# A change to a kernel

A Trainium2 kernel in raw Bass. Each change is traced through the code before it is run; then its result is given, and at the end why.

## The inputs

From the reference program:

~~~python
kernel_name = 'mk_adaln_d1_jaxref_r8_efa4a6'
~~~

The reference program's inputs, by name, type and shape:

~~~text
L0_attn_x: float32 [2, 1024, 256]
L0_attn_g_norm: float32 [256]
L0_attn_Wq: float32 [256, 2048]
L0_attn_Wkv: float32 [256, 256]
L0_attn_Wout: float32 [2048, 256]
L0_attn_g_out: float32 [256]
L0_ffn_router_w: float32 [8, 256]
L0_ffn_w1: float32 [8, 352, 256]
L0_ffn_w2: float32 [8, 256, 176]
L0_c: float32 [2, 256]
L0_wmod: float32 [256, 1536]
~~~

## The kernel

This version passes the check below. Parts that the changes do not touch are left out, as marked.

~~~python
from contextlib import ExitStack
import numpy as np
import concourse.bass as bass
from concourse import mybir
P = 128
BANK = 512
B, N, D = 2, 1024, 256
EPS_LN = 1e-5
EPS_Q = 1e-12 / 256.0
EPS_K = 1e-12
POOL_CONSTANTS = (-0.5, 1.5, EPS_LN, EPS_K, EPS_Q)
KC = D // P
HEADS, DH = 16, 128
PAIRS = HEADS // 2
NT = N // P
CH = N // BANK
STEPS = 2 * NT
ITERS = B * PAIRS
E, TOPK, INNER = 8, 2, 176
ROWS = E * INNER
# ... lines 21 to 26 stand in the diff
F32R = mybir.dt.float32r
U32 = mybir.dt.uint32
ALU = mybir.AluOpType
ACT = mybir.ActivationFunctionType
AX = mybir.AxisListType
HI, LO = 0, 1
PASSES = ((LO, HI), (HI, HI), (HI, LO))
def shape_constants():
    select = np.zeros((P, ROWS), np.float32)
    for k in range(2 * E):
        select[k, (k % E) * INNER:(k % E + 1) * INNER] = 1.0
    not_hi = np.zeros((P, 1), np.float32)
# ... lines 39 to 45 stand in the diff
        def sb(name, shape, dt=F32, where=ctx):
            return where.enter_context(nc.sbuf_tensor(name, shape, dt))
        def sem(name):
            return ctx.enter_context(nc.semaphore(name))
        small = sb("small", [P, SMALL])
        ident = small[:, 0:P]
        experts = small[:, P + 1:SMALL]
# ... lines 53 to 60 left out
        resid = sb("resid", [P, B * NT, D])
        xT = [sb(f"xT{b}", [P, 2, KC, N], F32R) for b in range(B)]
        LNS = 4 * GROUPS
        ln_stats = sb("ln_stats", [P, LNS, GT, 6])
        ln_mv = sb("ln_mv", [P, LNS, GT, 2])
        ln_r = sb("ln_r", [P, LNS, GT])
        ln_nb = sb("ln_nb", [P, LNS, GT])
# ... lines 68 to 74 stand in the diff
        w_hi = sb("w_hi", [P, 2 * PAIRS, KC * D // 2], F32R, where=early)
# ... lines 76 to 129 stand in the diff
        pX = ctx.enter_context(nc.psum_tensor("pX", [P, BANK], F32))
# ... lines 131 to 140 stand in the diff
            "cond_exp cond_den silu_ready mod_ready mod_copied mod_done").split())
        constants_made = sem("constants_made")
        (ln_sem, stats_ready, rstd_chain, rstd_ready, normed, modulated) = map(sem, (
            "ln_sem stats_ready rstd_chain rstd_ready normed modulated").split())
        (whi_ready, wlo_ready) = map(sem, "whi_ready wlo_ready".split())
        (x_job_ready, x_bank_free) = map(sem, "x_job_ready x_bank_free".split())
        (q_copied, q_ss_ready, q_chain, q_rn_ready, qn_ready, t_hi_ready, t_lo_ready) = map(sem, (
            "q_copied q_ss_ready q_chain q_rn_ready qn_ready t_hi_ready t_lo_ready").split())
        (v_hi_ready, v_lo_ready) = map(sem, "v_hi_ready v_lo_ready".split())
        (scores_ready, phi_ready, p32_ready, plo_ready, psum_added, pv_done) = map(sem, (
            "scores_ready phi_ready p32_ready plo_ready psum_added pv_done").split())
# ... lines 152 to 171 stand in the diff
            it, s = it + s // STEPS, s % STEPS
            return 7 * (2 * it + s // NT) + max(s % NT, 1)
        def step(it, s):
            return STEPS * it + s
        def ln_first(g):
            return 2 * g
        def ln_third(g):
            return 2 * GROUPS + 2 * g
        tokens = x.rearrange("b (t p) f -> p (b t) f", p=P)
# ... lines 181 to 189 left out
        def _(sp):
            sp.dma_start(condT[:, :, :], cond).then_inc(dma_c, 16)
            for g in range(GROUPS):
# ... lines 193 to 198 stand in the diff
            sp.dma_start(wkv_raw[:, :, :], wkv.rearrange("(k p) n -> p k n", p=P)).then_inc(dma_wkv, 16)
            sp.dma_start(w_raw[:, :, :], wq.rearrange("(k p) n -> p k n", p=P)).then_inc(dma_wq, 16)
            sp.wait_ge(whi_ready, KC + 2)
            sp.wait_ge(wlo_ready, KC + 2)
# ... lines 203 to 227 left out
            def loads(it, b, first, last):
                if not (first and b == 0):
                    sp.wait_ge(y_bank_free, y_job(2 * it - 1, 4))
                load_wout(2 * it + 1, 1, woutb_in)
                if not (b == B - 1 and last):
                    sp.wait_ge(q_copied, q_job(2 + it + 1, 3))
                    if not isinstance(it, int) or it + 2 < ITERS:
# ... lines 235 to 258 stand in the diff
            sp.wait_ge(dma_out, 16 * GROUPS)
        @block.gpsimd
        def _(pool):
# ... lines 262 to 310 left out
        def _(act):
# ... lines 312 to 323 left out
            def normalise(n, src):
                act.wait_ge(rstd_ready, n + 1)
                for t in range(GT):
                    nc.scalar.activation(z[:, t, :], src[:, t, :], ACT.Identity, scale=ln_r[:, n, t:t + 1],
                                         bias=ln_nb[:, n, t:t + 1]).then_inc(normed, 1)
            def transposed_hi(i, b, c):
# ... lines 330 to 335 stand in the diff
                normalise(ln_first(g), resid[:, GT * g:GT * g + GT, :])
                normalise(ln_first(g) + 1, z)
                transposed_hi(g, g // 2, g % 2)
# ... lines 339 to 360 left out
            def t_hi(dst, bank_job):
                act.wait_ge(x_job_ready, bank_job)
                nc.scalar.copy(dst, pX[:, :]).then_inc(t_hi_ready, 1)
            def chunk(c):
                return slice(c * BANK, (c + 1) * BANK)
# ... lines 366 to 374 left out
            for c in range(CH):
                t_hi(qT[:, 0, HI, chunk(c)], 6 * B + 4 + c + 1)
            def o_hi(head, free):
                act.wait_ge(pv_done, NT * (head + 1))
# ... lines 379 to 384 stand in the diff
                    t = step(it, s)
                    act.wait_ge(scores_ready, t + 1)
                    if not (start and s < 4):
# ... lines 388 to 399 left out
                    if s in A_AT and not end:
                        c = A_AT.index(s)
                        t_hi(qT[:, 0, HI, chunk(c)], x_job(it, 6 + c))
                    if s == 0 and not start:
# ... lines 404 to 443 stand in the diff
            nc.vector.tensor_scalar(cond_e[:, :, :], cond_e[:, :, :], 1.0, None, ALU.add).then_inc(cond_den, 1)
            dve.wait_ge(cond_den, 1)
            nc.vector.reciprocal(cond_e[:, :, :], cond_e[:, :, :]).then_inc(cond_den, 1)
            dve.wait_ge(cond_den, 2)
            nc.vector.tensor_tensor(condT[:, :, :], condT[:, :, :], cond_e[:, :, :], ALU.mult).then_inc(cond_den, 1)
            dve.wait_ge(cond_den, 3)
            nc.vector.tensor_copy(silu_rows[:, :, :, :], condT[:, :, :].unsqueeze(3).broadcast_to([P, KC, B, P])).then_inc(silu_ready, 1)
            def ln(n, src, count=None):
                for t in range(GT):
                    ins = nc.vector.bn_stats(ln_stats[:, n, t, :], src[:, t, :])
                ins.then_inc(ln_sem, 1)
                dve.wait_ge(ln_sem, n + 1)
                for t in range(GT):
                    ins = nc.vector.bn_aggr(ln_mv[:, n, t, :], ln_stats[:, n, t, :])
                ins.then_inc(stats_ready, 1)
            def rows(b, which):
                return mod[:, b, which, :].unsqueeze(1).broadcast_to([P, GT, D])
            def transposed_lo(i, b, c):
                for k in range(KC):
                    dve.wait_ge(xt_hi_ready, KC * i + k + 1)
                    nc.vector.tensor_tensor(xT[b][:, LO, k, c * BANK:(c + 1) * BANK], pS[:, 0, k, :],
                                            xT[b][:, HI, k, c * BANK:(c + 1) * BANK], ALU.subtract).then_inc(xt_lo_ready, 1)
            def modulate(b, half_rows, count, normed_count):
                dve.wait_ge(normed, normed_count)
                nc.vector.tensor_tensor(z[:, :, :], z[:, :, :], rows(b, half_rows + SCALE), ALU.mult).then_inc(modulated, 1)
# ... lines 469 to 474 stand in the diff
                if g == 0:
                    dve.wait_ge(mod_copied, 2 * 3)
                    for h in (0, 3):
                        nc.vector.tensor_scalar(mod[:, :, h + SCALE, :], mod[:, :, h + SCALE, :], 1.0, None, ALU.add).then_inc(mod_done, 1)
# ... lines 479 to 506 left out
            def chunk(c):
                return slice(c * BANK, (c + 1) * BANK)
# ... lines 509 to 518 left out
            def t_lo(hi, dst, count):
                dve.wait_ge(t_hi_ready, count)
                nc.vector.tensor_tensor(dst, pX[:, :], hi, ALU.subtract).then_inc(x_bank_free, 1)
# ... lines 522 to 542 left out
            def add_head(head, k, parity, b, new):
                dve.wait_ge(y_job_ready, y_job(head, k + 1))
                dve.wait_ge(y_bank_free, y_job(head, 0))
                for i in range(2):
# ... lines 547 to 549 left out
                    if new:
                        ins = nc.vector.tensor_scalar(dst, src, rz[:, parity, t:t + 1], None, ALU.mult)
                    else:
# ... lines 553 to 558 stand in the diff
                for s in range(STEPS):
                    t, head, j = step(it, s), 2 * it + s // NT, s % NT
                    dve.wait_ge(p32_ready, t + 1)
# ... lines 562 to 589 left out
                    if s in OA_AT:
                        add_head(2 * it, OA_AT.index(s), 0, b, first)
                    if s == 0 and not start:
# ... lines 593 to 675 stand in the diff
            pe.wait_ge(dma_wmod, 16)
            for c in range(3):
                for b in range(B):
                    i = B * c + b
                    dst = pS[:, i // 2, i % 2, :] if i < 4 else pO[:, i % 2, :]
                    for k in range(KC):
                        mm = pe.matmul(dst, silu_rows[:, k, b, :], wmod_sb[:, k, c * BANK:(c + 1) * BANK], start=(k == 0), stop=(k == KC - 1))
                    mm.then_inc(mod_ready, 1)
            pe.wait_ge(dma_const, 16 * 3)
            def transpose_group(i):
                for k in range(KC):
                    if i:
                        pe.wait_ge(xt_lo_ready, KC * (i - 1) + k + 1)
                    for t in range(GT):
                        mm = pe.transpose(pS[:, 0, k, t * P:(t + 1) * P], z[:, t, k * P:(k + 1) * P], ident)
                    mm.then_inc(xt_ready, 1)
# ... lines 692 to 744 left out
            def sums(head, parity, free):
# ... lines 746 to 748 left out
                for t in range(NT):
                    mm = pe.matmul(pY[:, t:t + 1], psums[:, parity, t * P:(t + 1) * P], ones[:, :], start=True, stop=True)
                mm.then_inc(y_job_ready, 1)
            def project_out(head, k, parity, landed, count):
# ... lines 753 to 756 left out
                for i in range(2):
                    t = 2 * k + i
                    for p, (a, m) in enumerate(PASSES):
                        mm = pe.matmul(pY[:, i * D:(i + 1) * D], oT[:, a, t * P:(t + 1) * P], wout_sb[parity][:, m, :], start=(p == 0), stop=(p == 2))
# ... lines 761 to 766 stand in the diff
                for s in range(STEPS):
                    if not (end and s == STEPS - 1):
                        if not (start and s == 0):
# ... lines 770 to 794 left out
                    if s in OA_AT:
                        project_out(2 * it, OA_AT.index(s), 0, wouta_in, 16 * (it + 1))
                    if s:
# ... lines 798 to 877 stand in the diff
        "wq": np.asarray(inputs["L0_attn_Wq"]),
        "wkv": np.asarray(inputs["L0_attn_Wkv"]),
# ... lines 880 to 888 stand in the diff
    }
    nc = bacc.Bacc("TRN2", target_bir_lowering=False, num_devices=1)
    arrays, args = {}, []
# ... lines 892 to 898 left out
~~~

## The check

Each version is built for the chip and then run in the instruction-level simulator with its race detector on. The run must end, and the outputs must be finite and agree with the reference within bounds. A version can fail by a data race, a semaphore race, a deadlock, NaN or inf, wrong values, a read of memory that it has not written, or a refusal by the build. The simulator fills memory that was never written with NaN and refuses most reads of bytes that still belong to an earlier tile.

## Change 1, to the kernel above

~~~diff
--- before.py
+++ after.py
@@ -21,6 +21,7 @@
 RT = ROWS // P
 GROUPS = B * N // BANK
 GT = BANK // P
+TILE = 2 * KC * P + D
 SMALL = P + 1 + E
 SHIFT, SCALE, GATE = 0, 1, 2
 F32 = mybir.dt.float32
@@ -39,7 +40,7 @@
     not_hi[E:2 * E] = -1.0
     experts = np.tile(np.arange(E, dtype=np.float32), (P, 1))
     return np.concatenate([np.eye(P, dtype=np.float32), not_hi, experts, select], axis=1)
-def adaln_block(nc, x, g_norm, wq, wkv, wout, g_out, router, w_gate, w_up, w_down, cond, wmod,
+def adaln_block(nc, x, g_norm, wq, wkv, wout, g_out, router, experts_w, cond, wmod,
                 consts, out):
     ctx = ExitStack()
     with ctx:
@@ -68,7 +69,23 @@
         ln_t = sb("ln_t", [P, 3, GT])
         pool_c = sb("pool_c", [P, len(POOL_CONSTANTS), GT])
         z = sb("z", [P, GT, D])
-        wkv_raw = sb("wkv_raw", [P, KC, 2 * DH])
+        q_ss = sb("q_ss", [P, 4])
+        q_t = sb("q_t", [P, 3, 4])
+        q_rn = sb("q_rn", [P, 2, 4])
+        rz = sb("rz", [P, 2, NT])
+        router_raw = sb("router_raw", [P, KC, E])
+        router_sb = sb("router_sb", [P, 2, KC, E], F32R)
+        logits = sb("logits", [P, GT, E])
+        top = sb("top", [P, GT, 8])
+        top_at = sb("top_at", [P, GT, 8], U32)
+        top_f = sb("top_f", [P, GT, TOPK])
+        r_d = sb("r_d", [P, GT])
+        r_e = sb("r_e", [P, GT])
+        r_den = sb("r_den", [P, GT])
+        r_w = sb("r_w", [P, GT, TOPK])
+        r_one = sb("r_one", [P, GT, E])
+        r_two = sb("r_two", [P, GT, E])
+        route = sb("route", [P, GT, 2 * E])
         early = ExitStack()
         wmod_sb = sb("wmod_sb", [P, KC, 6 * D], where=early)
         w_raw = sb("w_raw", [P, KC, HEADS * DH], where=early)
@@ -76,54 +93,41 @@
         w_lo = sb("w_lo", [P, 2 * PAIRS, KC * D // 2], F32R, where=early)
         early.close()
         mid = ExitStack()
+        psums = sb("psums", [P, 2, N], where=mid)
+        oT = sb("oT", [P, 2, N], F32R, where=mid)
+        wout_sb = [sb(f"wout_sb{h}", [P, 2, D], F32R, where=mid) for h in range(2)]
         p32 = sb("p32", [P, 4, N], where=mid)
         phi = sb("phi", [P, 4, N], F32R, where=mid)
         plo = sb("plo", [P, 2, N], F32R, where=mid)
-        psums = sb("psums", [P, 2, N], where=mid)
-        oT = sb("oT", [P, 2, N], F32R, where=mid)
-        wout_sb = [sb(f"wout_sb{h}", [P, 2, D], F32R, where=mid) for h in range(2)]
-        kT = [sb(f"kT{b}", [P, 2, N], F32R, where=mid) for b in range(B)]
-        v = [sb(f"v{b}", [P, 2, NT, DH], F32R, where=mid) for b in range(B)]
+        kT1 = sb("kT1", [P, 2, N], F32R, where=mid)
+        v1 = sb("v1", [P, 2, NT, DH], F32R, where=mid)
         qT = sb("qT", [P, 2, 2, N], F32R, where=mid)
         qn = sb("qn", [P, NT, 2, DH], where=mid)
         q_raw = sb("q_raw", [P, 2, 2, 2, DH], where=mid)
         q_sq = sb("q_sq", [P, 2, 2, DH], where=mid)
-        q_ss = sb("q_ss", [P, 4], where=mid)
-        q_t = sb("q_t", [P, 3, 4], where=mid)
-        q_rn = sb("q_rn", [P, 2, 4], where=mid)
-        rz = sb("rz", [P, 2, NT], where=mid)
         wq_sb = sb("wq_sb", [P, 2, KC, D], F32R, where=mid)
+        kT0 = sb("kT0", [P, 2, N], F32R, where=mid)
+        v0 = sb("v0", [P, 2, NT, DH], F32R, where=mid)
         wkv_sb = sb("wkv_sb", [P, 2, KC, D], F32R, where=mid)
+        wkv_raw = sb("wkv_raw", [P, KC, 2 * DH], where=mid)
         mid.close()
+        kT, v = [kT0, kT1], [v0, v1]
         late = ExitStack()
-        gu_w = sb("gu_w", [P, 2, 2, KC, ROWS], F32R, where=late)
-        down_w = sb("down_w", [P, 2, RT, D], F32R, where=late)
-        e_raw = sb("e_raw", [P, KC, ROWS], where=late)
-        down_raw = e_raw[:, :, :].rearrange("p k n -> p (k n)").rearrange("p (r f) -> p r f", f=D)
-        x_again = sb("x_again", [P, GT, D], where=late)
-        logits = sb("logits", [P, GT, E], where=late)
-        top = sb("top", [P, GT, 8], where=late)
-        top_at = sb("top_at", [P, GT, 8], U32, where=late)
-        top_f = sb("top_f", [P, GT, TOPK], where=late)
-        r_d = sb("r_d", [P, GT], where=late)
-        r_e = sb("r_e", [P, GT], where=late)
-        r_den = sb("r_den", [P, GT], where=late)
-        r_w = sb("r_w", [P, GT, TOPK], where=late)
-        r_one = sb("r_one", [P, GT, E], where=late)
-        r_two = sb("r_two", [P, GT, E], where=late)
-        route = sb("route", [P, GT, 2 * E], where=late)
-        rT_hi = sb("rT_hi", [2 * E, BANK], F32R, where=late)
-        rT = sb("rT", [2 * E, B * N], F32R, where=late)
-        select_raw = sb("select_raw", [2 * E, ROWS], where=late)
-        select = sb("select", [2 * E, ROWS], F32R, where=late)
-        router_raw = sb("router_raw", [P, KC, E], where=late)
-        router_sb = sb("router_sb", [P, 2, KC, E], F32R, where=late)
+        sb("still_used", [P, 2 * N + 2 * N + 2 * 2 * D], where=late)
+        expert_w = sb("expert_w", [P, RT, 2, TILE], F32R, where=late)
         act_s = sb("act_s", [P, 2, BANK], where=late)
         act_u = sb("act_u", [P, BANK], where=late)
         act_a = sb("act_a", [P, 2, BANK], where=late)
         act_hi = sb("act_hi", [P, 2, BANK], F32R, where=late)
         act_lo = sb("act_lo", [P, 2, BANK], F32R, where=late)
         o_sb = sb("o_sb", [P, GT, D], where=late)
+        loop_only = 10 * N + 2 * N + 2 * NT * DH + 4 * N + NT * 2 * DH + 8 * DH + 4 * DH + 2 * KC * D
+        sb("up_to_kT0", [P, loop_only - RT * 2 * TILE - 9 * BANK - GT * D], where=late)
+        x_again = sb("x_again", [P, GT, D], where=late)
+        rT = sb("rT", [2 * E, 2, BANK], F32R, where=late)
+        rT_hi = sb("rT_hi", [2 * E, BANK], F32R, where=late)
+        select = sb("select", [2 * E, ROWS], F32R, where=late)
+        e_raw = sb("e_raw", [P, 2, TILE], where=late)
         late.close()
         pS = ctx.enter_context(nc.psum_tensor("pS", [P, 2, CH, BANK], F32))
         pO = ctx.enter_context(nc.psum_tensor("pO", [P, CH, BANK], F32))
@@ -131,10 +135,12 @@
         pY = ctx.enter_context(nc.psum_tensor("pY", [P, BANK], F32))
         wq_split = nc.dram_tensor("wq_split", [ITERS, P, 2, KC * D], F32, kind="Internal").ap()
         wout_split = nc.dram_tensor("wout_split", [2 * ITERS, P, 2, D], F32, kind="Internal").ap()
+        select_dram = nc.dram_tensor("select_dram", [2 * E, ROWS], F32, kind="Internal").ap()
         (dma_c, dma_const, dma_wmod, dma_wq, dma_wkv, dma_wout, dma_scratch, dma_out,
-         wq_in, wouta_in, woutb_in, dma_w1, dma_w2, dma_w3, dma_moe) = map(sem, (
+         wq_in, wouta_in, woutb_in, dma_router, dma_select, select_in) = map(sem, (
              "dma_c dma_const dma_wmod dma_wq dma_wkv dma_wout dma_scratch dma_out "
-             "wq_in wouta_in woutb_in dma_w1 dma_w2 dma_w3 dma_moe").split())
+             "wq_in wouta_in woutb_in dma_router dma_select select_in").split())
+        e_raw_in = [sem(f"e_raw_in{i}") for i in range(2)]
         dma_x = [sem(f"dma_x{g}") for g in range(GROUPS)]
         x_again_in = sem("x_again_in")
         (cond_exp, cond_den, silu_ready, mod_ready, mod_copied, mod_done) = map(sem, (
@@ -152,20 +158,20 @@
         (o_hi_ready, o_lo_ready, y_job_ready, y_bank_free) = map(sem, (
             "o_hi_ready o_lo_ready y_job_ready y_bank_free").split())
         (xt_ready, xt_hi_ready, xt_lo_ready) = map(sem, "xt_ready xt_hi_ready xt_lo_ready".split())
-        (logits_ready, logits_copied, top_ready, route_chain, exp_ready, route_ready, rT_psum,
-         rT_hi_ready, rT_ready) = map(sem, (
-             "logits_ready logits_copied top_ready route_chain exp_ready route_ready rT_psum "
-             "rT_hi_ready rT_ready").split())
-        (gu_ready, cw_ready, silu_done, u_done, a_done, ahi_done, alo_done, down_done, o_mul,
-         o_done, ehi_ready, elo_ready, misc_ready) = map(sem, (
-             "gu_ready cw_ready silu_done u_done a_done ahi_done alo_done down_done o_mul "
-             "o_done ehi_ready elo_ready misc_ready").split())
+        (top_ready, route_chain, exp_ready, route_ready, rT_hi_ready) = map(sem, (
+            "top_ready route_chain exp_ready route_ready rT_hi_ready").split())
+        (router_hi, router_lo, gu_ready, cw_ready, silu_done, u_done, a_done, ahi_done, alo_done, down_done, o_mul,
+         o_done, ehi_ready, elo_ready) = map(sem, (
+             "router_hi router_lo gu_ready cw_ready silu_done u_done a_done ahi_done alo_done down_done o_mul "
+             "o_done ehi_ready elo_ready").split())
         def q_job(n, k):
             return 4 * n + k + 1
         def t_job(n, k):
             return 2 * B + 4 * n + k + 1
         def x_job(it, k):
             return 6 * B + 6 + 8 * it + k + 1
+        def between_job(g, k):
+            return x_job(ITERS - 1, 2 + 4 * g + k)
         def y_job(head, k):
             return 5 * head + k + 1
         def added(it, s):
@@ -193,6 +199,8 @@
                 sp.dma_start(resid[:, GT * g:GT * g + GT, :], tokens[:, GT * g:GT * g + GT, :]).then_inc(dma_x[g], 16)
                 if g == 0:
                     sp.dma_start(wmod_sb[:, :, :], wmod.rearrange("(k p) n -> p k n", p=P)).then_inc(dma_wmod, 16)
+            sp.dma_start(router_raw[:, :, :], router.rearrange("(k p) e -> p k e", p=P)).then_inc(dma_router, 16)
+            sp.dma_start(select_dram, consts[0:2 * E, SMALL:SMALL + ROWS]).then_inc(dma_select, 16)
             sp.dma_start(small[:, :], consts[:, 0:SMALL]).then_inc(dma_const, 16)
             sp.dma_start(gnorm[:, :], g_norm).then_inc(dma_const, 16)
             sp.dma_start(gout[:, :], g_out.rearrange("(a f) -> a f", a=1).broadcast_to([P, D])).then_inc(dma_const, 16)
@@ -235,24 +243,31 @@
                         load_wq(it + 2)
                     sp.wait_ge(y_bank_free, y_job(2 * it, 4))
                     load_wout(2 * it + 2, 0, wouta_in)
+            def load_x_again(g):
+                if g:
+                    sp.wait_ge(modulated, 2 * GROUPS + 4 * g - 2)
+                sp.dma_start(x_again[:, :, :], tokens[:, GT * g:GT * g + GT, :]).then_inc(x_again_in, 16)
+            def load_expert(t):
+                sp.dma_start(e_raw[:, t % 2, :], experts_w[t, :, :]).then_inc(e_raw_in[t % 2], 16)
             for b in range(B):
                 loads(PAIRS * b, b, True, False)
                 with sp.Fori(PAIRS * b + 1, PAIRS * b + PAIRS - 2) as it:
                     loads(it, b, False, False)
                 loads(PAIRS * b + PAIRS - 2, b, False, False)
+                if b == B - 1:
+                    sp.wait_ge(y_bank_free, y_job(2 * (ITERS - 1) - 2, 4))
+                    load_x_again(0)
+                    sp.wait_ge(dma_select, 16)
+                    sp.dma_start(select[:, :].bitcast(F32), select_dram).then_inc(select_in, 16)
+                    for t in range(2):
+                        load_expert(t)
                 loads(PAIRS * b + PAIRS - 1, b, False, True)
-            sp.wait_ge(y_bank_free, y_job(2 * ITERS - 1, 4))
-            sp.dma_start(router_raw[:, :, :], router.rearrange("(k p) e -> p k e", p=P)).then_inc(dma_moe, 16)
-            sp.dma_start(select_raw[:, :], consts[0:2 * E, SMALL:SMALL + ROWS]).then_inc(dma_moe, 16)
-            sp.dma_start(x_again[:, :, :], tokens[:, 0:GT, :]).then_inc(x_again_in, 16)
-            sp.dma_start(e_raw[:, :, :], w_gate.rearrange("(k p) n -> p k n", p=P)).then_inc(dma_w1, 16)
-            sp.wait_ge(elo_ready, 1)
-            sp.dma_start(e_raw[:, :, :], w_up.rearrange("(k p) n -> p k n", p=P)).then_inc(dma_w2, 16)
-            sp.wait_ge(elo_ready, 2)
-            sp.dma_start(down_raw, w_down.rearrange("(r p) f -> p r f", p=P)).then_inc(dma_w3, 16)
-            for g in range(1, GROUPS):
-                sp.wait_ge(modulated, 2 * GROUPS + 4 * g - 2)
-                sp.dma_start(x_again[:, :, :], tokens[:, GT * g:GT * g + GT, :]).then_inc(x_again_in, 16)
+            load_x_again(1)
+            for t in range(2, RT):
+                sp.wait_ge(elo_ready, t - 1)
+                load_expert(t)
+            for g in range(2, GROUPS):
+                load_x_again(g)
             for g in range(GROUPS):
                 sp.wait_ge(o_done, g + 1)
                 sp.dma_start(out_tokens[:, GT * g:GT * g + GT, :], o_sb[:, :, :]).then_inc(dma_out, 16)
@@ -330,6 +345,8 @@
                 for k in range(KC):
                     act.wait_ge(xt_ready, KC * i + k + 1)
                     nc.scalar.copy(xT[b][:, HI, k, c * BANK:(c + 1) * BANK], pS[:, 0, k, :]).then_inc(xt_hi_ready, 1)
+            act.wait_ge(dma_router, 16)
+            nc.scalar.copy(router_sb[:, HI, :, :], router_raw[:, :, :]).then_inc(router_hi, 1)
             for g in range(GROUPS):
                 if g:
                     act.wait_ge(xt_ready, KC * g)
@@ -379,6 +396,29 @@
                 if free:
                     act.wait_ge(y_job_ready, y_job(head - 1, 4))
                 nc.scalar.copy(oT[:, HI, :].rearrange("p (c n) -> p c n", c=CH), pO[:, :, :]).then_inc(o_hi_ready, 1)
+            def between(slot):
+                for g in range(GROUPS):
+                    stage = slot - BETWEEN[g]
+                    if stage == NORMALISE_1:
+                        if g:
+                            act.wait_ge(x_job_ready, between_job(g - 1, 1))
+                        normalise(ln_third(g), resid[:, GT * g:GT * g + GT, :])
+                    if stage == NORMALISE_2:
+                        normalise(ln_third(g) + 1, resid[:, GT * g:GT * g + GT, :])
+                    if stage in TRANSPOSE_AT:
+                        k, c = TRANSPOSE_AT.index(stage), g % 2
+                        t_hi(xT[g // 2][:, HI, k, chunk(c)], between_job(g, k))
+                    if stage == ROUTE_EXP:
+                        act.wait_ge(top_ready, g + 1)
+                        nc.scalar.activation(r_e[:, :], r_d[:, :], ACT.Exp).then_inc(exp_ready, 1)
+                    if stage == ROUTE_T:
+                        act.wait_ge(x_job_ready, between_job(g, 3))
+                        if g:
+                            act.wait_ge(x_bank_free, between_job(g - 1, 3))
+                        nc.scalar.copy(rT_hi[:, :], pX[0:2 * E, :]).then_inc(rT_hi_ready, 1)
+            def split_hi(t):
+                act.wait_ge(e_raw_in[t % 2], 16 * (t // 2 + 1))
+                nc.scalar.copy(expert_w[:, t, HI, :], e_raw[:, t % 2, :]).then_inc(ehi_ready, 1)
             def steps(it, b, first, last):
                 start, end = b == 0 and first, b == B - 1 and last
                 for s in range(STEPS):
@@ -404,40 +444,26 @@
                         o_hi(2 * it - 1, True)
                     if s == NT:
                         o_hi(2 * it, not start)
+                    if end:
+                        between(s)
             act.wait_ge(dma_scratch, 16 * 8)
             iterations(act, steps)
             o_hi(2 * ITERS - 1, True)
-            act.wait_ge(y_bank_free, y_job(2 * ITERS - 1, 4))
-            act.wait_ge(dma_moe, 32)
-            nc.scalar.copy(select[:, :], select_raw[:, :]).then_inc(misc_ready, 1)
-            nc.scalar.copy(router_sb[:, HI, :, :], router_raw[:, :, :]).then_inc(misc_ready, 1)
-            for i, landed in enumerate((dma_w1, dma_w2, dma_w3)):
-                act.wait_ge(landed, 16)
-                nc.scalar.copy(gu_w[:, i, HI, :, :] if i < 2 else down_w[:, HI, :, :], e_raw[:, :, :] if i < 2 else down_raw).then_inc(ehi_ready, 1)
-            for g in range(GROUPS):
-                if g:
-                    act.wait_ge(xt_ready, KC * (GROUPS + g))
-                normalise(ln_third(g), resid[:, GT * g:GT * g + GT, :])
-                act.wait_ge(modulated, 2 * GROUPS + 4 * g + 2)
-                normalise(ln_third(g) + 1, resid[:, GT * g:GT * g + GT, :])
-                transposed_hi(GROUPS + g, g // 2, g % 2)
-                act.wait_ge(top_ready, g + 1)
-                nc.scalar.activation(r_e[:, :], r_d[:, :], ACT.Exp).then_inc(exp_ready, 1)
-                act.wait_ge(rT_psum, g + 1)
-                if g:
-                    act.wait_ge(rT_ready, g)
-                nc.scalar.copy(rT_hi[:, :], pX[0:2 * E, :]).then_inc(rT_hi_ready, 1)
-            for g in range(GROUPS):
-                for t in range(RT):
-                    n = RT * g + t
-                    act.wait_ge(gu_ready, n + 1)
-                    if before(g, t) > 0:
-                        act.wait_ge(u_done, before(g, t))
-                    nc.scalar.activation(act_s[:, t % 2, :], pS[:, t % 2, 0, :], ACT.Silu).then_inc(silu_done, 1)
-                    act.wait_ge(a_done, n + 1)
-                    if before(g, t) > 0:
-                        act.wait_ge(down_done, before(g, t))
-                    nc.scalar.copy(act_hi[:, t % 2, :], act_a[:, t % 2, :]).then_inc(ahi_done, 1)
+            act.wait_ge(psum_added, 7 * 2 * ITERS)
+            for t in range(AHEAD):
+                split_hi(t)
+            for n in range(GROUPS * RT):
+                act.wait_ge(gu_ready, n + 1)
+                if n >= 2:
+                    act.wait_ge(u_done, n - 1)
+                nc.scalar.activation(act_s[:, n % 2, :], pS[:, n % 2, 0, :], ACT.Silu).then_inc(silu_done, 1)
+                act.wait_ge(a_done, n + 1)
+                if n >= 2:
+                    act.wait_ge(down_done, n - 1)
+                nc.scalar.copy(act_hi[:, n % 2, :], act_a[:, n % 2, :]).then_inc(ahi_done, 1)
+                if n + AHEAD < RT:
+                    split_hi(n + AHEAD)
+                between(STEPS + n)
         @block.vector
         def _(dve):
             dve.wait_ge(cond_exp, 1)
@@ -469,6 +495,8 @@
                 dve.wait_ge(modulated, count)
                 nc.vector.tensor_tensor(z[:, :, :], z[:, :, :], rows(b, half_rows + SHIFT), ALU.add).then_inc(modulated, 1)
                 dve.wait_ge(modulated, count + 1)
+            dve.wait_ge(router_hi, 1)
+            nc.vector.tensor_tensor(router_sb[:, LO, :, :], router_raw[:, :, :], router_sb[:, HI, :, :], ALU.subtract).then_inc(router_lo, 1)
             for g in range(GROUPS):
                 dve.wait_ge(dma_x[g], 16)
                 ln(ln_first(g), resid[:, GT * g:GT * g + GT, :])
@@ -553,6 +581,66 @@
                         ins = nc.vector.scalar_tensor_tensor(out=dst, in0=src, scalar=rz[:, parity, t:t + 1], in1=dst,
                                                              op0=ALU.mult, op1=ALU.add)
                 ins.then_inc(y_bank_free, 1)
+            chain = [0]
+            def link(ins):
+                chain[0] += 1
+                ins.then_inc(route_chain, 1)
+                dve.wait_ge(route_chain, chain[0])
+            def between(slot):
+                for g in range(GROUPS):
+                    stage = slot - BETWEEN[g]
+                    b, m = g // 2, 2 * GROUPS + 4 * g
+                    here = resid[:, GT * g:GT * g + GT, :]
+                    if stage == STATS_1:
+                        dve.wait_ge(y_bank_free, y_job(HEADS * (b + 1) - 1, 4))
+                        ln(ln_third(g), here)
+                    if stage == GATE_ADD:
+                        dve.wait_ge(normed, 2 * GT * GROUPS + 2 * GT * g + GT)
+                        nc.vector.tensor_tensor(z[:, :, :], z[:, :, :], rows(b, GATE), ALU.mult).then_inc(modulated, 1)
+                        dve.wait_ge(modulated, m + 1)
+                        dve.wait_ge(x_again_in, 16 * (g + 1))
+                        nc.vector.tensor_tensor(here, z[:, :, :], x_again[:, :, :], ALU.add).then_inc(modulated, 1)
+                        dve.wait_ge(modulated, m + 2)
+                        ln(ln_third(g) + 1, here)
+                    if stage == MODULATE:
+                        modulate(b, 3, m + 3, 2 * GT * GROUPS + 2 * GT * g + 2 * GT)
+                    if stage in TRANSPOSE_AT:
+                        k, c = TRANSPOSE_AT.index(stage), g % 2
+                        t_lo(xT[b][:, HI, k, chunk(c)], xT[b][:, LO, k, chunk(c)], t_job(ITERS, KC * g + k))
+                    if stage == LOGITS:
+                        dve.wait_ge(x_job_ready, between_job(g, 2))
+                        nc.vector.tensor_copy(logits[:, :, :], pX[:, 0:GT * E].rearrange("p (t e) -> p t e", e=E)).then_inc(x_bank_free, 1)
+                        dve.wait_ge(x_bank_free, between_job(g, 2))
+                        for t in range(GT):
+                            ins = nc.vector.max(top[:, t, :], logits[:, t, :])
+                        link(ins)
+                        for t in range(GT):
+                            ins = nc.vector.max_index(top_at[:, t, :], top[:, t, :], logits[:, t, :])
+                        link(ins)
+                        link(nc.vector.tensor_copy(top_f[:, :, :], top_at[:, :, 0:TOPK]))
+                        nc.vector.tensor_tensor(r_d[:, :], top[:, :, 1], top[:, :, 0], ALU.subtract).then_inc(top_ready, 1)
+                    if stage == ROUTE_EXP:
+                        dve.wait_ge(exp_ready, g + 1)
+                        link(nc.vector.tensor_scalar(r_den[:, :], r_e[:, :], 1.0, None, ALU.add))
+                        link(nc.vector.reciprocal(r_w[:, :, 0], r_den[:, :]))
+                        link(nc.vector.tensor_tensor(r_w[:, :, 1], r_w[:, :, 0], r_e[:, :], ALU.mult))
+                        for t in range(GT):
+                            nc.vector.tensor_scalar(r_one[:, t, :], experts, top_f[:, t, 0:1], r_w[:, t, 0:1], ALU.is_equal, ALU.mult)
+                            ins = nc.vector.tensor_scalar(r_two[:, t, :], experts, top_f[:, t, 1:2], r_w[:, t, 1:2], ALU.is_equal, ALU.mult)
+                        link(ins)
+                        if g:
+                            dve.wait_ge(x_job_ready, between_job(g - 1, 3))
+                        nc.vector.tensor_tensor(route[:, :, 0:E], r_one[:, :, :], r_two[:, :, :], ALU.add)
+                        nc.vector.tensor_tensor(route[:, :, E:2 * E], r_one[:, :, :], r_two[:, :, :], ALU.add).then_inc(route_ready, 1)
+                    if stage == ROUTE_T:
+                        dve.wait_ge(rT_hi_ready, g + 1)
+                        if g >= 2:
+                            dve.wait_ge(cw_ready, RT * (g - 1))
+                        nc.vector.scalar_tensor_tensor(out=rT[:, g % 2, :], in0=rT_hi[:, :], scalar=small[0:2 * E, P:P + 1],
+                                                       in1=pX[0:2 * E, :], op0=ALU.mult, op1=ALU.add).then_inc(x_bank_free, 1)
+            def split_lo(t):
+                dve.wait_ge(ehi_ready, t + 1)
+                nc.vector.tensor_tensor(expert_w[:, t, LO, :], e_raw[:, t % 2, :], expert_w[:, t, HI, :], ALU.subtract).then_inc(elo_ready, 1)
             def steps(it, b, first, last):
                 start, end = b == 0 and first, b == B - 1 and last
                 before_b = b - 1 if first else b
@@ -593,83 +681,44 @@
                         o_lo(2 * it - 1)
                     if s == NT:
                         o_lo(2 * it)
+                    if end:
+                        between(s)
             dve.wait_ge(dma_scratch, 16 * 8)
             iterations(dve, steps)
             o_lo(2 * ITERS - 1)
+            split_lo(0)
             row_sums(2 * ITERS - 1, 1)
             for k in range(4):
                 add_head(2 * ITERS - 1, k, 1, B - 1, False)
-            dve.wait_ge(misc_ready, 2)
-            nc.vector.tensor_tensor(router_sb[:, LO, :, :], router_raw[:, :, :], router_sb[:, HI, :, :], ALU.subtract).then_inc(misc_ready, 1)
-            for i in range(3):
-                dve.wait_ge(ehi_ready, i + 1)
-                raw = e_raw[:, :, :] if i < 2 else down_raw
-                hi, lo = [gu_w[:, i, s, :, :] if i < 2 else down_w[:, s, :, :] for s in (HI, LO)]
-                nc.vector.tensor_tensor(lo, raw, hi, ALU.subtract).then_inc(elo_ready, 1)
-            dve.wait_ge(y_bank_free, y_job(2 * ITERS - 1, 4))
-            chain = [0]
-            def link(ins):
-                chain[0] += 1
-                ins.then_inc(route_chain, 1)
-                dve.wait_ge(route_chain, chain[0])
-            for g in range(GROUPS):
-                b, m = g // 2, 2 * GROUPS + 4 * g
-                here = resid[:, GT * g:GT * g + GT, :]
-                ln(ln_third(g), here)
-                dve.wait_ge(normed, 2 * GT * GROUPS + 2 * GT * g + GT)
-                nc.vector.tensor_tensor(z[:, :, :], z[:, :, :], rows(b, GATE), ALU.mult).then_inc(modulated, 1)
-                dve.wait_ge(modulated, m + 1)
-                dve.wait_ge(x_again_in, 16 * (g + 1))
-                nc.vector.tensor_tensor(here, z[:, :, :], x_again[:, :, :], ALU.add).then_inc(modulated, 1)
-                dve.wait_ge(modulated, m + 2)
-                ln(ln_third(g) + 1, here)
-                modulate(b, 3, m + 3, 2 * GT * GROUPS + 2 * GT * g + 2 * GT)
-                transposed_lo(GROUPS + g, b, g % 2)
-                dve.wait_ge(logits_ready, g + 1)
-                link(nc.vector.tensor_copy(logits[:, :, :], pY[:, 0:GT * E].rearrange("p (t e) -> p t e", e=E)))
-                for t in range(GT):
-                    ins = nc.vector.max(top[:, t, :], logits[:, t, :])
-                link(ins)
-                for t in range(GT):
-                    ins = nc.vector.max_index(top_at[:, t, :], top[:, t, :], logits[:, t, :])
-                link(ins)
-                link(nc.vector.tensor_copy(top_f[:, :, :], top_at[:, :, 0:TOPK]))
-                nc.vector.tensor_tensor(r_d[:, :], top[:, :, 1], top[:, :, 0], ALU.subtract).then_inc(top_ready, 1)
-                dve.wait_ge(exp_ready, g + 1)
-                link(nc.vector.tensor_scalar(r_den[:, :], r_e[:, :], 1.0, None, ALU.add))
-                link(nc.vector.reciprocal(r_w[:, :, 0], r_den[:, :]))
-                link(nc.vector.tensor_tensor(r_w[:, :, 1], r_w[:, :, 0], r_e[:, :], ALU.mult))
-                for t in range(GT):
-                    nc.vector.tensor_scalar(r_one[:, t, :], experts, top_f[:, t, 0:1], r_w[:, t, 0:1], ALU.is_equal, ALU.mult)
-                    ins = nc.vector.tensor_scalar(r_two[:, t, :], experts, top_f[:, t, 1:2], r_w[:, t, 1:2], ALU.is_equal, ALU.mult)
-                link(ins)
-                if g:
-                    dve.wait_ge(rT_psum, g)
-                nc.vector.tensor_tensor(route[:, :, 0:E], r_one[:, :, :], r_two[:, :, :], ALU.add)
-                nc.vector.tensor_tensor(route[:, :, E:2 * E], r_one[:, :, :], r_two[:, :, :], ALU.add).then_inc(route_ready, 1)
-                dve.wait_ge(rT_hi_ready, g + 1)
-                nc.vector.scalar_tensor_tensor(out=rT[:, g * BANK:(g + 1) * BANK], in0=rT_hi[:, :], scalar=small[0:2 * E, P:P + 1],
-                                               in1=pX[0:2 * E, :], op0=ALU.mult, op1=ALU.add).then_inc(rT_ready, 1)
-            for g in range(GROUPS):
-                for t in range(RT):
-                    n = RT * g + t
-                    dve.wait_ge(silu_done, n + 1)
-                    if n:
-                        dve.wait_ge(a_done, n)
-                    nc.vector.tensor_tensor(act_u[:, :], act_s[:, t % 2, :], pS[:, t % 2, 1, :], ALU.mult).then_inc(u_done, 1)
-                    dve.wait_ge(u_done, n + 1)
-                    dve.wait_ge(cw_ready, n + 1)
-                    if before(g, t) > 0:
-                        dve.wait_ge(ahi_done, before(g, t))
-                    nc.vector.tensor_tensor(act_a[:, t % 2, :], act_u[:, :], pX[:, :], ALU.mult).then_inc(a_done, 1)
-                    dve.wait_ge(ahi_done, n + 1)
-                    nc.vector.tensor_tensor(act_lo[:, t % 2, :], act_a[:, t % 2, :], act_hi[:, t % 2, :], ALU.subtract).then_inc(alo_done, 1)
+                if k == 1:
+                    split_lo(1)
+            for t in range(2, AHEAD):
+                split_lo(t)
+            def output(g):
                 dve.wait_ge(down_done, RT * (g + 1))
                 if g:
                     dve.wait_ge(dma_out, 16 * g)
                 nc.vector.tensor_tensor(o_sb[:, :, :], pO[:, :, :].rearrange("p c (t f) -> p (c t) f", f=D), rows(g // 2, 3 + GATE), ALU.mult).then_inc(o_mul, 1)
                 dve.wait_ge(o_mul, g + 1)
                 nc.vector.tensor_tensor(o_sb[:, :, :], o_sb[:, :, :], resid[:, GT * g:GT * g + GT, :], ALU.add).then_inc(o_done, 1)
+            for n in range(GROUPS * RT):
+                dve.wait_ge(silu_done, n + 1)
+                if n:
+                    dve.wait_ge(a_done, n)
+                nc.vector.tensor_tensor(act_u[:, :], act_s[:, n % 2, :], pS[:, n % 2, 1, :], ALU.mult).then_inc(u_done, 1)
+                dve.wait_ge(u_done, n + 1)
+                dve.wait_ge(cw_ready, n + 1)
+                if n >= 2:
+                    dve.wait_ge(ahi_done, n - 1)
+                nc.vector.tensor_tensor(act_a[:, n % 2, :], act_u[:, :], pY[:, :], ALU.mult).then_inc(a_done, 1)
+                if n and n % RT == 0:
+                    output(n // RT - 1)
+                if n + AHEAD < RT:
+                    split_lo(n + AHEAD)
+                dve.wait_ge(ahi_done, n + 1)
+                nc.vector.tensor_tensor(act_lo[:, n % 2, :], act_a[:, n % 2, :], act_hi[:, n % 2, :], ALU.subtract).then_inc(alo_done, 1)
+                between(STEPS + n)
+            output(GROUPS - 1)
         @block.tensor
         def _(pe):
             pe.wait_ge(silu_ready, 1)
@@ -761,6 +810,69 @@
                 mm.then_inc(y_job_ready, 1)
             pe.wait_ge(x_bank_free, 6 * B + 6)
             scores(0, 0)
+            def between(slot):
+                for g in range(GROUPS):
+                    stage = slot - BETWEEN[g]
+                    if stage in TRANSPOSE_AT:
+                        k = TRANSPOSE_AT.index(stage)
+                        pe.wait_ge(modulated, 2 * GROUPS + 4 * g + 4)
+                        pe.wait_ge(x_bank_free, between_job(g, k) - 1)
+                        for t in range(GT):
+                            mm = pe.transpose(pX[:, t * P:(t + 1) * P], z[:, t, k * P:(k + 1) * P], ident)
+                        mm.then_inc(x_job_ready, 1)
+                    if stage == LOGITS:
+                        pe.wait_ge(x_bank_free, between_job(g, 1))
+                        pe.wait_ge(router_lo, 1)
+                        for t in range(GT):
+                            at = (g % 2) * BANK + t * P
+                            for p, (a, m) in enumerate(PASSES):
+                                for c in range(KC):
+                                    mm = pe.matmul(pX[:, t * E:(t + 1) * E], xT[g // 2][:, a, c, at:at + P], router_sb[:, m, c, :],
+                                                   start=(p == 0 and c == 0), stop=(p == 2 and c == KC - 1))
+                        mm.then_inc(x_job_ready, 1)
+                    if stage == ROUTE_T:
+                        pe.wait_ge(route_ready, g + 1)
+                        pe.wait_ge(x_bank_free, between_job(g, 2))
+                        for t in range(GT):
+                            mm = pe.transpose(pX[0:2 * E, t * P:(t + 1) * P], route[:, t, :], ident)
+                        mm.then_inc(x_job_ready, 1)
+            def up(n):
+                g, t = n // RT, n % RT
+                if n >= 2:
+                    pe.wait_ge(u_done, n - 1)
+                if g == 0:
+                    pe.wait_ge(elo_ready, t + 1)
+                if t == 0:
+                    pe.wait_ge(x_bank_free, between_job(g, 1))
+                for u in range(2):
+                    for p, (a, m) in enumerate(PASSES):
+                        for c in range(KC):
+                            at = (KC * u + c) * P
+                            mm = pe.matmul(pS[:, n % 2, u, :], expert_w[:, t, a, at:at + P],
+                                           xT[g // 2][:, m, c, (g % 2) * BANK:(g % 2 + 1) * BANK],
+                                           start=(p == 0 and c == 0), stop=(p == 2 and c == KC - 1))
+                mm.then_inc(gu_ready, 1)
+            def routing(n):
+                g, t = n // RT, n % RT
+                if t == 0:
+                    pe.wait_ge(x_bank_free, between_job(g, 3))
+                if n:
+                    pe.wait_ge(a_done, n)
+                else:
+                    pe.wait_ge(select_in, 16)
+                    pe.wait_ge(y_bank_free, y_job(2 * ITERS - 1, 4))
+                pe.matmul(pY[:, :], select[:, t * P:(t + 1) * P], rT[:, g % 2, :], start=True, stop=True).then_inc(cw_ready, 1)
+            def down(n):
+                g, t = n // RT, n % RT
+                pe.wait_ge(alo_done, n + 1)
+                if t == 0 and g:
+                    pe.wait_ge(o_mul, g)
+                for i in range(GT):
+                    for p, (a, m) in enumerate(PASSES):
+                        w = (act_hi, act_lo)[a][:, n % 2, i * P:(i + 1) * P]
+                        mm = pe.matmul(pO[:, i // 2, (i % 2) * D:(i % 2 + 1) * D], w, expert_w[:, t, m, 2 * KC * P:TILE],
+                                       start=(t == 0 and p == 0 and i % 2 == 0), stop=(t == RT - 1 and p == 2), skip_group_check=True)
+                mm.then_inc(down_done, 1)
             def steps(it, b, first, last):
                 start, end = b == 0 and first, b == B - 1 and last
                 q_batch = b + 1 if last else b
@@ -798,80 +910,44 @@
                         weighted_values(it, b, s - 1, start and s == 1)
                     elif not start:
                         weighted_values(it - 1, b - 1 if first else b, STEPS - 1, False)
+                    if end:
+                        between(s)
             iterations(pe, steps)
             weighted_values(ITERS - 1, B - 1, STEPS - 1, False)
             sums(2 * ITERS - 1, 1, True)
             for k in range(4):
                 project_out(2 * ITERS - 1, k, 1, woutb_in, 16 * ITERS)
-            pe.wait_ge(misc_ready, 3)
-            for g in range(GROUPS):
-                pe.wait_ge(modulated, 2 * GROUPS + 4 * g + 4)
-                if g == 0:
+                if k == 1:
                     pe.wait_ge(p32_ready, STEPS * ITERS)
-                transpose_group(GROUPS + g)
-                pe.wait_ge(xt_lo_ready, KC * (GROUPS + g + 1))
-                pe.wait_ge(y_bank_free, y_job(2 * ITERS - 1, 4))
-                if g:
-                    pe.wait_ge(top_ready, g)
-                for t in range(GT):
-                    at = (g % 2) * BANK + t * P
-                    for p, (a, m) in enumerate(PASSES):
-                        for c in range(KC):
-                            mm = pe.matmul(pY[:, t * E:(t + 1) * E], xT[g // 2][:, a, c, at:at + P], router_sb[:, m, c, :],
-                                           start=(p == 0 and c == 0), stop=(p == 2 and c == KC - 1))
-                mm.then_inc(logits_ready, 1)
-                pe.wait_ge(route_ready, g + 1)
-                if g:
-                    pe.wait_ge(rT_ready, g)
-                for t in range(GT):
-                    mm = pe.transpose(pX[0:2 * E, t * P:(t + 1) * P], route[:, t, :], ident)
-                mm.then_inc(rT_psum, 1)
-            pe.wait_ge(elo_ready, 3)
-            pe.wait_ge(rT_ready, GROUPS)
-            def up(g, t):
-                n = RT * g + t
-                if before(g, t) > 0:
-                    pe.wait_ge(u_done, before(g, t))
-                for u in range(2):
-                    for p, (a, m) in enumerate(PASSES):
-                        for c in range(KC):
-                            mm = pe.matmul(pS[:, t % 2, u, :], gu_w[:, u, a, c, t * P:(t + 1) * P],
-                                           xT[g // 2][:, m, c, (g % 2) * BANK:(g % 2 + 1) * BANK],
-                                           start=(p == 0 and c == 0), stop=(p == 2 and c == KC - 1))
-                mm.then_inc(gu_ready, 1)
-                if n:
-                    pe.wait_ge(a_done, n)
-                pe.matmul(pX[:, :], select[:, t * P:(t + 1) * P], rT[:, g * BANK:(g + 1) * BANK], start=True, stop=True).then_inc(cw_ready, 1)
-            def down(g, t):
-                pe.wait_ge(alo_done, RT * g + t + 1)
-                if t == 0 and g:
-                    pe.wait_ge(o_mul, g)
-                for i in range(GT):
-                    for p, (a, m) in enumerate(PASSES):
-                        w = (act_hi, act_lo)[a][:, t % 2, i * P:(i + 1) * P]
-                        mm = pe.matmul(pO[:, i // 2, (i % 2) * D:(i % 2 + 1) * D], w, down_w[:, m, t, :],
-                                       start=(t == 0 and p == 0 and i % 2 == 0), stop=(t == RT - 1 and p == 2), skip_group_check=True)
-                mm.then_inc(down_done, 1)
-            up(0, 0)
-            for g in range(GROUPS):
-                for t in range(RT):
-                    if t + 1 < RT:
-                        up(g, t + 1)
-                    elif g + 1 < GROUPS:
-                        up(g + 1, 0)
-                    down(g, t)
+                    up(0)
+            routing(0)
+            up(1)
+            for n in range(GROUPS * RT):
+                if n + 1 < GROUPS * RT:
+                    routing(n + 1)
+                if n + 2 < GROUPS * RT:
+                    up(n + 2)
+                down(n)
+                between(STEPS + n)
 B_AT = [0, 2]
 Q_AT = [3, 5, 7, 9]
 A_AT = [12, 13]
 Z_B, Z_A = 1, 10
 OB_AT = [2, 3, 4, 6]
 OA_AT = [11, 12, 13, 14]
-def before(g, t):
-    return RT * g + t - 1 if t >= 2 else RT * g - t
+STATS_1, NORMALISE_1, GATE_ADD, NORMALISE_2, MODULATE = range(5)
+TRANSPOSE_AT = (5, 6)
+LOGITS, ROUTE_EXP, ROUTE_T = 7, 8, 9
+BETWEEN = (1, 13, 20, 32)
+AHEAD = 3
+def row_tiles(w1, w2):
+    def stationary(w):
+        return w.reshape(RT, P, KC, P).transpose(0, 3, 2, 1).reshape(RT, P, KC * P)
+    down = w2.transpose(0, 2, 1).reshape(RT, P, D)
+    return np.concatenate([stationary(w1[:, :INNER]), stationary(w1[:, INNER:]), down], axis=2)
 def kernel(**inputs):
     import concourse.bacc as bacc
     from concourse.bass_utils import run_bass_kernel_spmd
-    w1 = np.asarray(inputs["L0_ffn_w1"])
     laid_out = {
         "x": np.asarray(inputs["L0_attn_x"]),
         "g_norm": np.asarray(inputs["L0_attn_g_norm"]).reshape(KC, P).T,
@@ -880,9 +956,7 @@
         "wout": np.asarray(inputs["L0_attn_Wout"]),
         "g_out": np.asarray(inputs["L0_attn_g_out"]),
         "router": np.asarray(inputs["L0_ffn_router_w"]).T,
-        "w_gate": w1[:, :INNER].reshape(ROWS, D).T,
-        "w_up": w1[:, INNER:].reshape(ROWS, D).T,
-        "w_down": np.asarray(inputs["L0_ffn_w2"]).transpose(0, 2, 1).reshape(ROWS, D),
+        "experts_w": row_tiles(np.asarray(inputs["L0_ffn_w1"]), np.asarray(inputs["L0_ffn_w2"])),
         "cond": np.asarray(inputs["L0_c"]).T.reshape(KC, P, B).transpose(1, 0, 2),
         "wmod": np.asarray(inputs["L0_wmod"]),
         "consts": shape_constants(),
~~~

### Trace

1. Hunks in order.
 - Constants: `TILE = 768`; `RT` = 11, `GROUPS` = 4.
 - Signature: `experts_w` replaces three weights. The router tensors and small q tensors become permanent.
 - `mid` is reordered, and `wkv_raw` joins it.
 - `late` is laid out by hand with the pads `still_used` and `up_to_kT0`.
 - Semaphores: `dma_router`, `dma_select`, `e_raw_in[2]`, `select_in`, `router_hi` and `router_lo` arrive, with the job number `between_job`; several others go.
 - SP: early router and select copies, `load_x_again`, `load_expert`.
 - ACT, DVE and PE each get `between(slot)`, called in the last iteration and in the expert loop.
 - The expert loop is flattened to n = 0..43, and routing weights move from `pX` to `pY`.
 - Host: `row_tiles`.

2. Does `late` land where intended? In fp32 words per partition, `psums` 2048, `oT` 2048 and `wout_sb` 1024 give 5120, equal to `still_used`. `loop_only` = 10240+2048+2048+4096+2048+1024+512+1024 = 23040. `expert_w` 16896, act tiles 4608 and `o_sb` 1024 make 22528, so the pad is 512 and `x_again` begins at `kT0`. `x_again` and `rT` fill `kT0`. `rT_hi` 512 and `select` 1408 sit in `v0`. `e_raw` 1536 takes the last 128 of `v0`, all 1024 of `wkv_sb` and 384 of `wkv_raw`. `late` ends at 33664, below `mid`'s 33792.

3. Does early data collide with the new order? `early` is 3072+3·4096 = 15360 words. `psums` through `plo` is exactly 15360, so `wkv_raw`, `kT0` and `wkv_sb` stay clear of it. ACT and DVE both pass `wait_ge(dma_scratch, 16 * 8)` before the loop. The `load_wout` prologue is left out. The total cannot be formed because lines 53 to 60 are left out. Growth is about 1 KiB: the old peak was 33320+512 words, the new one 33792 plus roughly 308.

4. Are `x_again(0)`, `select` and `e_raw` loaded over live data? SP waits `y_bank_free >= y_job(28, 4)`. Head 28 belongs to batch 1, so its completed addition follows all of batch 0's scores and values, the last readers of `kT0` and `v0`. `wkv_sb` and `wkv_raw` serve the projections before that. The select copy waits `dma_select` 16 after its DRAM write. The new bytes are dead there.

5. Job numbers. `between_job(g,k)` = 141+4g+k. The last iteration's B jobs are 139 and 140, at slots 0 and 2; its Q and A jobs are skipped. Group 0 transposes at slots 6 and 7 as jobs 141 and 142, logits at 8 as 143, route at 10 as 144. Each is released by one DVE increment of `x_bank_free`. `t_job(ITERS, 0)` = 4+64+1 = 69, one past the 68 earlier `t_hi_ready` increments. Groups 1 and 2 overlap at slots 20 to 22, but group 1's jobs end at slot 22 and group 2's start at 25, so counts stay monotone.

6. Can ACT stall inside the last iteration? At slot 2 ACT waits `rstd_ready >= 9`, supplied from `ln(8)` at DVE slot 1, whose own wait needs only head 15. The name `POOL_CONSTANTS` with `EPS_LN` points to Pool for rstd, and Pool's lines are left out and unchanged. If Pool also produced `psum_added`, its program would finish all sums before the third norm, and ACT would wait for ever. The printed DVE step computes `t, head, j = step(it, s), 2 * it + s // NT, s % NT`. `plo` needs only t, while a per-head running sum needs `head` and `j`, and `added` counts sums per head. That points to DVE for the sums, leaving Pool free after iteration 14's q work. It is an inference, and the main residue of doubt.

7. Remaining stages of group 0. DVE slot 3 waits `normed` 36, from ACT slot 2. ACT slot 4 needs `rstd_ready` 10 after DVE's `ln(9)` at slot 3. PE slot 6 waits `modulated` 12, from DVE slot 5. PE has issued scores for step 7 by then and weighted values for step 5, which need only earlier `plo`. ACT slot 9 waits DVE's slot 8 `top_ready`; PE slot 10 waits DVE's slot 9 `route_ready`. No wait points forward.

8. `z` and `x_again` reuse. ACT's `NORMALISE_1` waits `x_job_ready >= between_job(g - 1, 1)`, so both transposes of the previous group completed. `load_x_again(g)` waits `modulated` 6+4g, which is the previous group's gate addition. SP loads experts up to t = 10 before `load_x_again(2)`. That last load needs `elo_ready` 9, which `split_lo(8)` gives at n = 5, slot 21, one slot ahead of group 2's gate addition at 22.

9. Expert splitting over loop buffers. ACT's `o_hi(31)` waits every `pv_done`, so PE is finished with `phi`, `plo`, `kT1`, `v1` and `qT`; `psum_added >= 224` finishes `p32`. `load_expert(t)` waits `elo_ready >= t - 1`, i.e. tile t-2 split by DVE, itself after ACT's `ehi_ready`. The parity semaphores give 16·(t//2+1) with one load in flight each.

10. Expert loop. At n = 0 PE has done `up(0)`, `routing(0)` and `up(1)`; it then issues `routing(1)` after `a_done` 1 and `up(2)` after `u_done` 1 and `elo_ready` 3. DVE does `split_lo(2)` before its loop, so that is met. At DVE n, `split_lo(n + 3)` waits ACT's split, which follows ACT's `ahi` and needs, of DVE's work at n, only `a_done` n+1, already issued.
At n = 11 `output(0)` waits `down_done` 11; PE's `down(10)` precedes `down(11)`, which waits `o_mul` 1. At n = 43 no further `up` is issued. `up(33)` needs job 154, freed at slot 38, n = 22, far earlier.

11. PSUM. `up(0)` waits `p32_ready` 256, so ACT has drained `pS`. `routing(0)` waits `y_job(31, 4)`, so `pY` is free; later ones wait `a_done`. `pO` is reused after DVE's last `o_lo`. The Trainium skill's PSUM page says a `first_mm` clears written bits but not data in its bank, so the sequential logit groups in `pX` stay intact. `down` starts only at even i, each once per bank, which leaves the odd columns to overwrite on cleared bits.

12. `rT` has two slots; group 2 writes after `cw_ready` 11, the last read of group 0. Values: `stationary` gives [tile, k-in-block, block, row], which matches `(KC * u + c) * P`; `down` has rows on partitions. GpSimd gets no PSUM operand, and `scalar_tensor_tensor` still has one PSUM tensor input.

13. Weighing: the printed lines show no cycle, no unordered reuse and no stale bytes. The riskiest new access is ACT's write of `expert_w` over `p32`, closed by `act.wait_ge(psum_added, 7 * 2 * ITERS)` together with `o_hi`. The forecast is a pass, with a deadlock through the unseen Pool order as the main alternative.

Verdict before the run: it passes the check (chance of passing: 69 in 100).

### Result

The version passed the check.

## Why change 1 passed

A near version failed with a semaphore race:

~~~text
SemaphoreRace: Activation (I-2359) waits for semaphore $114 e_raw_in >= 16, which can be met by SP (I-213) (incremented it to 16) and also by SP (I-214) (incremented it to 32): on hardware the wait may pass after either.
~~~

From that version to this one:

~~~diff
--- before.py
+++ after.py
@@ -138,7 +138,8 @@
         select_dram = nc.dram_tensor("select_dram", [2 * E, ROWS], F32, kind="Internal").ap()
         (dma_c, dma_const, dma_wmod, dma_wq, dma_wkv, dma_wout, dma_scratch, dma_out,
-         wq_in, wouta_in, woutb_in, dma_router, dma_select, select_in, e_raw_in) = map(sem, (
+         wq_in, wouta_in, woutb_in, dma_router, dma_select, select_in) = map(sem, (
              "dma_c dma_const dma_wmod dma_wq dma_wkv dma_wout dma_scratch dma_out "
-             "wq_in wouta_in woutb_in dma_router dma_select select_in e_raw_in").split())
+             "wq_in wouta_in woutb_in dma_router dma_select select_in").split())
+        e_raw_in = [sem(f"e_raw_in{i}") for i in range(2)]
         dma_x = [sem(f"dma_x{g}") for g in range(GROUPS)]
         x_again_in = sem("x_again_in")
@@ -248,5 +249,5 @@
                 sp.dma_start(x_again[:, :, :], tokens[:, GT * g:GT * g + GT, :]).then_inc(x_again_in, 16)
             def load_expert(t):
-                sp.dma_start(e_raw[:, t % 2, :], experts_w[t, :, :]).then_inc(e_raw_in, 16)
+                sp.dma_start(e_raw[:, t % 2, :], experts_w[t, :, :]).then_inc(e_raw_in[t % 2], 16)
             for b in range(B):
                 loads(PAIRS * b, b, True, False)
@@ -262,9 +263,8 @@
                         load_expert(t)
                 loads(PAIRS * b + PAIRS - 1, b, False, True)
+            load_x_again(1)
             for t in range(2, RT):
                 sp.wait_ge(elo_ready, t - 1)
                 load_expert(t)
-                if t == 4:
-                    load_x_again(1)
             for g in range(2, GROUPS):
                 load_x_again(g)
@@ -418,5 +418,5 @@
                         nc.scalar.copy(rT_hi[:, :], pX[0:2 * E, :]).then_inc(rT_hi_ready, 1)
             def split_hi(t):
-                act.wait_ge(e_raw_in, 16 * (t + 1))
+                act.wait_ge(e_raw_in[t % 2], 16 * (t // 2 + 1))
                 nc.scalar.copy(expert_w[:, t, HI, :], e_raw[:, t % 2, :]).then_inc(ehi_ready, 1)
             def steps(it, b, first, last):
~~~

The easiest place to break is the expert stream. SP issues `load_expert(0)` and `load_expert(1)` back to back, so two DMAs into `e_raw` are in flight together. In the near version both add to one `e_raw_in`; the message says ACT's wait for 16 can be met by SP I-213 or by I-214. Passing after the wrong one would let ACT copy a slot that had not landed. The DMA page of the Trainium skill states the rule: completion is not FIFO per issuing engine, and each in-flight slot needs its own semaphore.

Here `e_raw_in[t % 2]` gives each slot its own counter, and `act.wait_ge(e_raw_in[t % 2], 16 * (t // 2 + 1))` counts that slot alone. `sp.wait_ge(elo_ready, t - 1)` holds load t until tile t-2 is split, so each counter has one load outstanding.

The third hunk closes a different cycle (not run). Group 1's gate addition is at slot 15, inside the last iteration, and waits for `x_again_in` 32. The near version issued that load after `load_expert(4)`, which waits for `elo_ready` 3; DVE gives the first `elo_ready` only after `iterations(dve, steps)`. Now `load_x_again(1)` precedes that loop, behind the last `loads` call, and its own wait is only for `modulated` 10, reached at slot 3.

On a chip. No chip run of this version is shown, and a pass in the simulator leaves that open.

The trace in hindsight. The forecast was right. Step 9 decided it: the parity semaphores give "one load in flight each", which is what the near version lacked. One figure is false. Step 3 says "33792 plus roughly 308"; the moved small tensors come to 340 words, 40 for the q tensors and `rz` and 300 for the router, so 34132 against 33832, still about 1.2 KiB of growth. Step 8 checked group 2's `x_again` load but not group 1's, whose place before the expert loop matters. Step 6 rested on left-out Pool lines and an inference about who makes `psum_added`; the pass settles that there is no deadlock there, not which engine does the sums. Step 3's total also rested on left-out lines; the build settles that it fits.

To carry over. When a change streams tiles through two slots with both DMAs in flight, check that each slot has its own completion semaphore, or that a wait on a shared one counts every load in flight, and that its next load waits for the slot's last reader; then check that no load queued behind those waits is needed earlier by the engine that satisfies them.
